# A change to a kernel

A Trainium2 kernel in raw Bass. Each change is traced through the code before it is run; then its result is given, and at the end why.

## The inputs

From the reference program:

~~~python
kernel_name = 'mk_adaln_d1_jaxref_r4_82917f'
_drawn_inputs = setup_inputs
def setup_inputs(seed: int=0):
    np.random.seed(seed)
    _w = jnp.asarray
    def _L0_attn_setup():
        import jax, jax.numpy as jnp
        import numpy as np
        B, S, DIN, DIM = (1, 1024, 256, 256)
        NH, NKV = (16, 4)
        HD = DIM // NH
        GS = NH // NKV
        key = jax.random.key(seed)
        ks = jax.random.split(key, 5)
        def w(k, shape, fan_in):
            return jax.random.normal(k, shape, jnp.float32) * fan_in ** (-0.5)
        return {'x': jax.random.normal(ks[0], (B, S, DIN), jnp.float32), 'wq': w(ks[1], (DIM, DIN), DIN), 'wk': w(ks[2], (NKV * HD, DIN), DIN), 'wv': w(ks[3], (NKV * HD, DIN), DIN), 'wo': w(ks[4], (DIM, DIM), DIM)}
    _L0_attn_in = _L0_attn_setup()
    def _L0_ffn_setup():
        import jax, jax.numpy as jnp
        import numpy as np
        HIDDEN = 256
        INTER = 1024
        key = jax.random.key(seed)
        k1, k2, k3, k4, k5 = jax.random.split(key, 5)
        hidden_states = jax.random.normal(k1, (4, 512, HIDDEN), dtype=jnp.float32)
        W1 = jax.random.normal(k2, (HIDDEN, INTER), dtype=jnp.float32) * (1.0 / np.sqrt(HIDDEN))
        b1 = jax.random.normal(k3, (INTER,), dtype=jnp.float32) * 0.02
        W2 = jax.random.normal(k4, (INTER, HIDDEN), dtype=jnp.float32) * (1.0 / np.sqrt(INTER))
        b2 = jax.random.normal(k5, (HIDDEN,), dtype=jnp.float32) * 0.02
        return {'hidden_states': hidden_states, 'W1': W1, 'b1': b1, 'W2': W2, 'b2': b2}
    _L0_ffn_in = _L0_ffn_setup()
    _L0_c = _w((lambda *s: np.random.randn(*s).astype(np.float32) * 0.05)(2, 256))
    _L0_wmod = _w((lambda *s: np.random.randn(*s).astype(np.float32) * 0.05)(256, 6 * 256) * 256 ** (-0.5))
    _d = {'L0_attn_x': _L0_attn_in['x'], 'L0_attn_wq': _L0_attn_in['wq'], 'L0_attn_wk': _L0_attn_in['wk'], 'L0_attn_wv': _L0_attn_in['wv'], 'L0_attn_wo': _L0_attn_in['wo'], 'L0_ffn_W1': _L0_ffn_in['W1'], 'L0_ffn_b1': _L0_ffn_in['b1'], 'L0_ffn_W2': _L0_ffn_in['W2'], 'L0_ffn_b2': _L0_ffn_in['b2'], 'L0_c': _L0_c, 'L0_wmod': _L0_wmod}
    _x0 = _d['L0_attn_x']
    _d['L0_attn_x'] = jax.random.normal(jax.random.fold_in(jax.random.key(seed), 1), (2, 2048, 256), dtype=_x0.dtype)
    del _x0
    return _d
def setup_inputs(seed=0):
    import zlib
    import numpy as np
    out = dict(_drawn_inputs(seed))
    spreads = {}
    factors = {'L0_ffn_b1': 8.0, 'L0_ffn_b2': 8.0}
    for name, (base, spread) in spreads.items():
        noise = np.random.default_rng([zlib.crc32(name.encode()), seed]).standard_normal(out[name].shape)
        drawn = base * np.exp(spread * noise) if base else spread * noise
        out[name] = jnp.asarray(drawn.astype(out[name].dtype))
    for name, factor in factors.items():
        out[name] = (out[name] * factor).astype(out[name].dtype)
    return out
~~~

## The kernel

This version passes the check below. Parts that the changes do not touch are left out, as marked.

~~~python
from contextlib import ExitStack
import numpy as np
import concourse.bass as bass
from concourse import mybir
F32 = mybir.dt.float32
F32R = mybir.dt.float32r
BF16 = mybir.dt.bfloat16
ACT = mybir.ActivationFunctionType
ALU = mybir.AluOpType
AX_X = mybir.AxisListType.X
B, S, D = 2, 2048, 256
HEADS, GROUPS, HD = 16, 4, 16
GH = HEADS // GROUPS
INTER = 1024
EPS = 1e-5
SCALE = float(HD) ** -0.5
P = 128
CHUNK = 512
CT = CHUNK // P
CHUNKS = S // CHUNK
TILES = S // P
DH = D // P
MT = INTER // P
HALF_HEADS = HEADS // DH
Q_PARTS = (0, 0, 0, 1, 1, 2)
K_PARTS = (0, 1, 2, 0, 1, 0)
ROWS = len(Q_PARTS) * HD
SHIFT_ROWS = ROWS + 2
VW = 32
RING = 3
BEGUN = 1
DMA = 16
NEG = -3.0e38
BANKS = 8
MISC = 7
SCORE_BANKS = (0, 1, 2)
MAX_BANKS = (3, 4, 5)
OUT_BANK = 6
SPLIT = ()
PIECES = {"q": DH, "kv": DH, "wo": 2, "up": DH, "down": MT}
LEAD = 2.4
SCALES = 6
PROBS = 3
VALUES = 1.95
XN = 1
def columns(c, j):
    return CHUNK - max(0, j - CT * c) * P
def te_time(step):
    if step[0] == "scores":
        return columns(step[1], step[3])
    if step[0] == "values":
        return 4 * columns(step[1], step[3]) + 100
    if step[0] == "fill":
        return (3 if step[1] in SPLIT else 4) * CHUNK if step[1] in PIECES else 2 * CHUNK
    return 0
def ve_time(step):
    _, c, _, _, i, k = step
    return CHUNK + 64 if k < c else (i + 1) * P + 64
def make_plan():
    def fill(what, c, count):
        return [("fill", what, c, n, p) for n in range(count) for p in range(PIECES.get(what, 1))]
    def maxima(c, g):
        return [("max", c, g, m, i, k) for m in range(GH) for i in range(CT) for k in range(c + 1)]
    def project(c):
        steps = fill("kv", c, 1) + fill("q", c, 1) + [("middle", "kv", c, 0)]
        return steps + fill("q", c, DH)[DH:] + [("middle", "q", c, 0)] + fill("v", c, 1) + [("middle", "q", c, 1)]
    def stats(kind, c):
        return [(kind, c, i) for i in range(CT)]
# ... lines 69 to 73 left out
    def spread(steps, begin, end):
        for n, step in enumerate(steps):
            placed.append((begin + (n + 0.5) * (end - begin) / len(steps), len(placed), step))
# ... lines 77 to 113 left out
    middle, begin = [], 0
# ... lines 115 to 119 left out
        load = sum(ve_time(s) for s in steps)
# ... lines 121 to 128 left out
        begin = stop
    middle += [s for _, _, s in base[begin:]]
    for n in range(SCALES):
        placed_scale = 1 + 2.3 * n
        spot = next(k for k, s in enumerate(middle) if s[0] == "scores" and unit_of[s[1:4]] >= placed_scale)
        middle.insert(spot, ("scale", n))
    middle = [("load", CHUNKS - 1), ("shifts", 1)] + middle
    end = CHUNKS - 1
    maxima_0 = maxima(0, 0)
    loads = [("load", c) for c in range(CHUNKS - 1)]
    rows = [("negmax", 0, 0), ("maxrows", 0, 0)]
    intro = loads + stats("ln1", 0) + fill("mod", 0, 1) + [("shifts", 0)] + stats("xn1", 0) + fill("xT", 0, DH)
    intro += project(0) + fill("gate", 0, B) + [("split_up",)] + maxima_0 + rows
    turn = {}
    for ahead_too in (True, False):
        def ahead(steps):
            return steps if ahead_too else []
        up, down = fill("up", end, MT), fill("down", end, CT // 2)
        steps = ahead(loads + stats("ln1", 0) + [("shifts", 0)]) + [("fill", "oT", *rounds[-1], 0)]
# ... lines 148 to 150 left out
        for n, piece in enumerate(up):
# ... lines 152 to 155 left out
    return intro, middle + turn[True], middle + turn[False]
def ends(step):
    return step[0] == "fill" and step[4] == PIECES.get(step[1], 1) - 1
class Tally:
    def __init__(self, sections, count, base=0, chosen=None):
        self.base, self.upto, total = base, [], []
        for sec, steps in enumerate(sections):
            upto, sum_ = {}, 0
            for step in steps:
                sum_ += count(step) if count else step in chosen[sec]
                upto[step] = sum_
            self.upto.append(upto)
            total.append(sum_)
        self.intro, self.body = total[0], total[1]
    def value(self, sec, b, k):
        if sec == INTRO:
            return self.base + k
        return b * self.body + (self.intro + self.base + k)
    def before(self, sec, b):
        return self.value(sec, b, 0)
    def at(self, sec, b, step, plus=0):
        return self.value(sec, b, self.upto[sec][step] + plus)
INTRO, BODY, LAST = range(3)
def banks(sections):
    found, ring = [], (MISC,) + SCORE_BANKS
    for steps in sections:
        units = [n for n, s in enumerate(steps) if s[0] == "values"]
        here, turn = {}, 0
        for n, step in enumerate(steps):
            if step[0] == "fill" and step[:4] not in here:
                beside = units and n < units[-1]
                here[step[:4]] = MISC if beside else ring[turn % len(ring)]
                turn += not beside
        found.append(here)
    return found
def adaln_block(nc, x, w_q, w_kv, w_o, w_up, b_up, w_down, b_down, cond, w_mod, out):
# ... lines 192 to 196 left out
    def steps(kind, *rest):
        return lambda s: s[:1 + len(rest)] == (kind, *rest)
    def tally(select, by=1, base=0):
        return Tally(sections, lambda s: by if select(s) else 0, base)
    def last_tile(s, *kinds):
        return s[0] in kinds and s[2] == CT - 1
    def splits(s):
        return ends(s) and s[1] in ("q", "kv")
    def column(s):
        return s[3] if s[1] == "q" else DH
    fills = tally(ends, base=BEGUN)
# ... lines 208 to 223 left out
    xns = tally(lambda s: last_tile(s, "xn1", "xn2"))
    projections = tally(splits)
    stacks = [tally(lambda s, n=n: splits(s) and column(s) == n, DMA * len(Q_PARTS), DMA) for n in range(DH + 1)]
    vTs = tally(lambda s: ends(s) and s[1] == "kv")
    oTs = tally(lambda s: ends(s) and s[1] == "oT")
    biases = tally(lambda s: last_tile(s, "xn2"))
    scaled = tally(steps("scale"))
    shifted = [tally(steps("shifts", n)) for n in range(2)]
    with ExitStack() as ctx:
        def sb(name, shape, dt=F32):
            return ctx.enter_context(nc.sbuf_tensor(name, shape, dt))
        def sem(name):
            return ctx.enter_context(nc.semaphore(name))
        psum = ctx.enter_context(nc.psum_tensor("psum", [P, BANKS, CHUNK], F32))
        wq = sb("wq", [P, DH, D])
        wkv = sb("wkv", [P, DH, P])
        wo = sb("wo", [P, DH, D])
        wup = sb("wup", [P, DH, INTER])
        wdown = sb("wdown", [P, MT, D])
        wmod = sb("wmod", [P, DH, 6 * D])
        bup = sb("bup", [P, MT])
        bdown = sb("bdown", [P, D])
        wo_g = sb("wo_g", [P, DH, D])
        wdown_g = sb("wdown_g", [P, MT, D])
        bdown_g = sb("bdown_g", [P, D])
        cnd = sb("cnd", [P, DH, B])
        cnd_e = sb("cnd_e", [P, DH, B])
        cnd_r = sb("cnd_r", [P, DH, B])
# ... lines 252 to 254 left out
        shifts = sb("shifts", [P, 2, 2 * DH])
        gate = sb("gate", [P, B, 2 * D])
# ... lines 257 to 264 left out
        var_eps = sb("var_eps", [P, CT])
        neg_mean = sb("neg_mean", [P, CT])
        rstd = sb("rstd", [P, CT])
        shift = sb("shift", [P, CT])
        xn = sb("xn", [P, CT, D])
        hT = sb("hT", [P, DH, CHUNK])
        part = [sb(f"part{n}", [P, DH + 1, CHUNK], BF16) for n in range(3)]
        rest = sb("rest", [P, DH + 1, CHUNK])
        vT = sb("vT", [GROUPS * HD, CHUNK])
        q_stack = sb("q_stack", [P, 2, HEADS, CHUNK], BF16)
        k_stack = sb("k_stack", [P, GROUPS, S], BF16)
        values = sb("values", [P, TILES, GROUPS, VW])
        scratch = sb("scratch", [P, RING, CHUNK], BF16)
# ... lines 278 to 281 left out
        probs = sb("probs", [P, PROBS, GH, CHUNK])
        o_sb = sb("o_sb", [P, CHUNK])
        inv_sum = sb("inv_sum", [P, CT, GH])
        ctx_tok = sb("ctx_tok", [P, CT, GROUPS, GH * HD])
        ctxT = sb("ctxT", [P, DH, CHUNK])
        relu = sb("relu", [P, MT, CHUNK])
        gate_pos, gate_abs = relu[:, 0, :], relu[:, 1, :]
        s_cond = sem("cond_loaded")
        s_small = sem("biases_loaded")
        s_wmod = sem("wmod_loaded")
        s_wq = sem("wq_loaded")
        s_wffn = sem("wo_wffn_loaded")
        s_x = [sem(f"x_loaded{c}") for c in range(CHUNKS)]
        s_stack = [sem(f"stack_loaded{n}") for n in range(DH + 1)]
        s_negrow = sem("neg_rows_in_stack")
        s_out = [sem(f"out_stored{c}") for c in range(CHUNKS)]
        s_fill = sem("fill_ready")
        s_drained = [sem(f"bank_drained{n}") for n in range(BANKS)]
# ... lines 300 to 315 left out
        s_gate = sem("gate_steps")
        s_scaled = sem("weights_scaled")
        s_ln = sem("ln_steps")
        s_var = sem("var_ready")
        s_rstd = sem("rstd_ready")
        s_xn = sem("xn_ready")
        s_bias = sem("down_bias_added")
        s_hi = sem("high_part_ready")
        s_mid = sem("mid_part_ready")
        s_lo = sem("low_part_ready")
        s_vT = sem("vT_ready")
        s_apart = sem("waits_standing_alone")
        s_inv = sem("inv_sum_ready")
        def unit_columns(c, j):
            return max(0, j - CT * c) * P
        def slices(m, n=P):
            return slice(m * n, (m + 1) * n)
        def fill_end(what, c, n):
            return ("fill", what, c, n, PIECES.get(what, 1) - 1)
        def shape_oT(bank):
            return psum[:, bank, :].rearrange("p (i m v) -> p i m v", i=CT, m=GH)
        def batch_of(sec, b, step):
            ahead = step[0] == "shifts" and step[1] == 0 or step[0] == "ln1" and step[1] == 0 \
                or step[0] == "load" and step[1] < CHUNKS - 1
            return b + 1 if sec == BODY and ahead else b
        def ring_wait(eng, semaphore, tally, sec, b, n):
            eng.wait_ge(semaphore, tally.value(sec, b, max(n + 1, RING)))
        def wait_drained(eng, sec, b, what, c, n):
            bank = bank_in[sec][("fill", what, c, n)]
            eng.wait_ge(s_drained[bank], drains[bank].at(sec, b, fill_end(what, c, n)))
        def wait_filled(eng, sec, b, step):
            eng.wait_ge(s_fill, fills.at(sec, b, step))
        def wait_apart(eng, semaphore, value):
            eng.wait_ge(semaphore, value)
            eng.sem_inc(s_apart, 1)
        block = ctx.enter_context(nc.Block())
        @block.sync
        def _(sp):
            for s in s_out + s_stack + [s_negrow]:
                sp.sem_inc(s, DMA)
            for s in s_drained + [s_fill, s_o]:
                sp.sem_inc(s, BEGUN)
            def emit(sec, b):
                for step in sections[sec]:
                    kind = step[0]
                    if kind == "load":
                        c, of = step[1], batch_of(sec, b, step)
                        sp.wait_ge(s_out[c], 2 * DMA * of + DMA)
                        sp.dma_start(xs[:, c], x[bass.ds(of, 1), slices(c, CHUNK), :]
                                     .rearrange("a (t p) d -> p (a t) d", p=P)).then_inc(s_x[c], DMA)
                    elif splits(step):
                        _, what, c, _, _ = step
                        n = column(step)
                        parts = Q_PARTS if n < DH else K_PARTS
                        for p, written in enumerate((s_hi, s_mid, s_lo)):
                            sp.wait_ge(written, projections.at(sec, b, step))
                            for r in (r for r, q in enumerate(parts) if q == p):
                                if n < DH:
                                    sp.dma_start(q_stack[slices(r, HD), c % 2, slices(n, HALF_HEADS), :],
                                                 part[p][:, n, :]).then_inc(s_stack[n], DMA)
                                else:
                                    sp.dma_start(k_stack[slices(r, HD), :, slices(c, CHUNK)],
                                                 part[p][P // 2:P, n, :]).then_inc(s_stack[n], DMA)
                    elif kind == "maxrows":
                        _, c, g = step
                        sp.wait_ge(s_max_free, frees.at(sec, b, step))
                        sp.dma_start(q_stack[ROWS:SHIFT_ROWS, c % 2, slices(g, GH), :],
                                     neg_rows[:]).then_inc(s_negrow, DMA)
                    elif ends(step) and step[1] == "down":
                        _, _, c, n, _ = step
                        wait_drained(sp, sec, b, "down", c, n)
                        sp.dma_start(out[bass.ds(b, 1), slices(2 * c + n, CHUNK // 2), :]
                                     .rearrange("a (t p) d -> p (a t) d", p=P),
                                     xs[:, c, slices(n, 2), :]).then_inc(s_out[c], DMA)
            emit(INTRO, 0)
            with sp.Fori(0, B - 1) as b:
                emit(BODY, b)
            emit(LAST, B - 1)
            for c in range(CHUNKS):
                sp.wait_ge(s_out[c], 2 * DMA * B + DMA)
        @block.gpsimd
        def _(pool):
# ... lines 398 to 417 left out
            pool.wait_ge(s_silu, 1)
            nc.gpsimd.tensor_copy(silu_rep[:], silu[:].unsqueeze(3).to_broadcast([P, DH, B, P])).then_inc(s_rep, 1)
            def emit(sec, b):
                for step in sections[sec]:
                    kind = step[0]
                    if last_tile(step, "ln1", "ln2"):
                        pool.wait_ge(s_var, norms.at(sec, b, step))
                        nc.gpsimd.tensor_tensor(rstd[:], var_eps[:], mhalf[:], ALU.pow).then_inc(s_rstd, 1)
                        pool.wait_ge(s_rstd, rstds.at(sec, b, step, -1))
                        nc.gpsimd.tensor_tensor(shift[:], neg_mean[:], rstd[:], ALU.mult).then_inc(s_rstd, 1)
                    elif last_tile(step, "xn2"):
                        c = step[1]
                        pool.wait_ge(s_xn, xns.at(sec, b, step))
                        if c == 0:
                            pool.wait_ge(s_scaled, scaled.at(sec, b, ("scale", 1)))
                        nc.gpsimd.tensor_tensor(xs[:, c], xs[:, c],
                                                bdown_g[:].unsqueeze(1).to_broadcast([P, CT, D]),
                                                ALU.add).then_inc(s_bias, 1)
                    elif kind == "scale":
                        n = step[1]
                        if n == 0:
                            pool.wait_ge(s_gate, 5 * B)
                            pool.wait_ge(s_wffn, 3 * DMA)
                            pool.wait_ge(s_small, 2 * DMA)
                            wait_apart(pool, s_fill, fills.before(sec, b))
                        ga, gb = (gate[:, bass.ds(b, 1), slices(k, D)] for k in range(2))
                        if n == 0:
                            nc.gpsimd.tensor_tensor(wo_g[:], wo[:], ga.to_broadcast([P, DH, D]),
                                                    ALU.mult).then_inc(s_scaled, 1)
                        elif n == 1:
                            nc.gpsimd.tensor_tensor(bdown_g[:].unsqueeze(1), bdown[:].unsqueeze(1), gb,
                                                    ALU.mult).then_inc(s_scaled, 1)
                        else:
                            k = slices(n - 2, MT // (SCALES - 2))
                            nc.gpsimd.tensor_tensor(wdown_g[:, k, :], wdown[:, k, :],
                                                    gb.to_broadcast([P, MT // (SCALES - 2), D]),
                                                    ALU.mult).then_inc(s_scaled, 1)
                    elif splits(step):
                        n = column(step)
                        pool.wait_ge(s_mid, projections.at(sec, b, step))
                        nc.gpsimd.tensor_tensor(part[2][:, n, :], rest[:, n, :], part[1][:, n, :],
                                                ALU.subtract).then_inc(s_lo, 1)
                    elif kind == "scores" and step[1:4] in diagonal and step[4] % 2:
                        _, c, g, j, h = step
                        u, first = unit_no[(c, g, j)], unit_columns(c, j)
                        wait_apart(pool, s_exp, exps.at(sec, b, step))
                        p = probs[:, u % PROBS, h - 1:h + 1, first:first + P]
                        nc.gpsimd.affine_select(out=p, in_=p, compare_op=ALU.is_ge, fill=0.0, base=0,
                                                pattern=[[0, 2], [1, P]],
                                                channel_multiplier=-1).then_inc(s_masked, 1)
            emit(INTRO, 0)
            with pool.Fori(0, B - 1) as b:
                emit(BODY, b)
            emit(LAST, B - 1)
        @block.scalar
        def _(act):
            for k in range(DH):
                act.dma_start(cnd[:, k, :], cond[slices(k), :]).then_inc(s_cond, DMA)
            act.dma_start(wmod[:], w_mod.rearrange("(k p) n -> p k n", p=P)).then_inc(s_wmod, DMA)
            for w, src, done in ((wq, w_q, s_wq), (wkv, w_kv, s_wq), (wo, w_o, s_wffn),
                                 (wup, w_up, s_wffn), (wdown, w_down, s_wffn)):
                act.dma_start(w[:], src.rearrange("(k p) n -> p k n", p=P)).then_inc(done, DMA)
            act.dma_start(bup[:], b_up).then_inc(s_small, DMA)
            act.dma_start(bdown[:], b_down.partition_broadcast(P)).then_inc(s_small, DMA)
            act.sem_inc(s_exp, RING)
            act.wait_ge(s_cond, DH * DMA)
            nc.scalar.activation(cnd_e[:], cnd[:], ACT.Exp, scale=-1.0).then_inc(s_cexp, 1)
            def split_high(sec, b, step, n):
                act.wait_ge(s_stack[n], stacks[n].at(sec, b, step, -DMA * len(Q_PARTS)))
                wait_filled(act, sec, b, step)
                bank = bank_in[sec][step[:4]]
                nc.scalar.activation(part[0][:, n, :], psum[:, bank, :], ACT.Copy).then_inc(s_hi, 1)
            def emit(sec, b):
                for step in sections[sec]:
                    kind = step[0]
                    if kind == "scores":
                        _, c, g, j, h = step
                        u, first = unit_no[(c, g, j)], unit_columns(c, j)
                        n = u * GH + h
                        act.wait_ge(s_scores, scores.at(sec, b, step))
                        nc.scalar.activation(probs[:, u % PROBS, h, first:], psum[:, SCORE_BANKS[n % RING], first:],
                                             ACT.Exp, scale=SCALE).then_inc(s_exp, 1)
                    elif kind in ("xn1", "xn2"):
                        _, c, i = step
                        if i == 0:
                            act.wait_ge(s_rstd, rstds.at(sec, b, ("ln" + kind[2], c, CT - 1)))
                            act.wait_ge(s_fill, fills.at(sec, b, step))
                        last = nc.scalar.activation(xn[:, i, :], xs[:, c, i, :], ACT.Identity,
                                                    scale=rstd[:, i:i + 1], bias=shift[:, i:i + 1])
                        if i == CT - 1:
                            last.then_inc(s_xn, 1)
                    elif kind == "values" and step[3] == CT * (step[1] + 1) - 1:
                        act.wait_ge(s_pv, rounds.at(sec, b, step))
                        nc.scalar.activation(o_sb[:], psum[:, OUT_BANK, :], ACT.Copy).then_inc(s_o, 1)
                    elif kind == "middle":
                        _, what, c, n = step
                        wait_drained(act, sec, b, what, c, n)
                        n = n if what == "q" else DH
                        nc.scalar.activation(part[1][:, n, :], rest[:, n, :], ACT.Copy).then_inc(s_mid, 1)
                    if not ends(step):
                        continue
                    _, what, c, n, _ = step
                    bank = bank_in[sec][step[:4]]
                    src, done = psum[:, bank, :], s_drained[bank]
                    if what in ("xT", "hT"):
                        norm = ("xT", "hT").index(what)
                        if c == 0:
                            act.wait_ge(s_shifts[norm], shifted[norm].at(sec, b, ("shifts", norm)))
                        wait_filled(act, sec, b, step)
                        nc.scalar.activation(hT[:, n, :], src, ACT.Identity, scale=shifts[:, norm, DH + n:DH + n + 1],
                                             bias=shifts[:, norm, n:n + 1]).then_inc(done, 1)
                    elif what == "q":
                        split_high(sec, b, step, n)
                    elif what == "kv":
                        wait_filled(act, sec, b, step)
                        nc.scalar.activation(vT[:], psum[0:P // 2, bank, :], ACT.Copy).then_inc(s_vT, 1)
                        split_high(sec, b, step, DH)
                    elif what == "ctxT":
                        wait_filled(act, sec, b, step)
                        nc.scalar.activation(ctxT[:, n, :], src, ACT.Copy).then_inc(done, 1)
                    elif what == "up":
                        wait_filled(act, sec, b, step)
                        nc.scalar.activation(relu[:, n, :], src, ACT.Relu, bias=bup[:, n:n + 1]).then_inc(done, 1)
            emit(INTRO, 0)
            with act.Fori(0, B - 1) as b:
# ... lines 543 to 545 left out
        def _(dve):
            dve.sem_inc(s_max_free, RING)
            pair_of_ones = float(np.array([0x3F803F80], np.uint32).view(np.float32)[0])
            nc.vector.memset(k_stack[ROWS:SHIFT_ROWS, :, :].bitcast(F32), pair_of_ones).then_inc(s_const, 1)
            def emit(sec, b):
                for step in sections[sec]:
# ... lines 552 to 576 left out
                    elif kind == "maxrows":
                        _, c, g = step
                        n = maxes.upto[sec][step] - 1
                        dve.wait_ge(s_negrow, negrows.at(sec, b, step, -DMA))
                        dve.wait_ge(s_max_ready, maxes.at(sec, b, step))
                        nc.vector.tensor_copy(neg_rows[:], psum[:].bitcast(BF16)[0:2 * GH * CT, MAX_BANKS[n % RING], 0:P])\
                            .then_inc(s_max_free, 1)
                    elif kind in ("ln1", "ln2"):
                        _, c, i = step
                        if kind == "ln1":
                            dve.wait_ge(s_x[c], DMA * batch_of(sec, b, step) + DMA)
                        else:
                            wait_drained(dve, sec, b, "wo", c, i // 2)
                        last = nc.vector.bn_stats(stats[:, i, :], xs[:, c, i, :])
                        if i == CT - 1:
                            last.then_inc(s_ln, 1)
                            wait_apart(dve, s_ln, lns.at(sec, b, step, -2))
                            for t in range(CT):
                                last = nc.vector.bn_aggr(mv[:, t, :], stats[:, t, :])
                            last.then_inc(s_ln, 1)
                            dve.wait_ge(s_ln, lns.at(sec, b, step, -1))
                            nc.vector.tensor_scalar(neg_mean[:], mv[:, :, 0], -1.0, None, ALU.mult).then_inc(s_ln, 1)
                            nc.vector.tensor_scalar(var_eps[:], mv[:, :, 1], EPS, None, ALU.add).then_inc(s_var, 1)
                    elif kind == "shifts":
                        norm = step[1]
                        if sec == INTRO:
                            dve.wait_ge(s_mod, 2)
                        elif norm == 0:
                            wait_drained(dve, sec, b, "xT", CHUNKS - 1, DH - 1)
                        else:
                            bank = bank_in[BODY][("fill", "hT", CHUNKS - 1, DH - 1)]
                            dve.wait_ge(s_drained[bank], drains[bank].before(sec, b))
                        dve.sem_inc(s_apart, 1)
                        nc.vector.tensor_copy(shifts[:, norm, :].unsqueeze(2),
# ... lines 611 to 641 left out
                    elif splits(step):
                        n = column(step)
                        dve.wait_ge(s_hi, projections.at(sec, b, step))
                        nc.vector.tensor_tensor(rest[:, n, :], psum[:, bank, :], part[0][:, n, :],
                                                ALU.subtract).then_inc(done, 1)
                    elif what == "v":
                        wait_filled(dve, sec, b, step)
                        nc.vector.tensor_copy(values[:, slices(c, CT), :, 0:HD],
                                              psum[:, bank, 0:CT * GROUPS * HD]
                                              .rearrange("p (t g d) -> p t g d", t=CT, g=GROUPS)).then_inc(done, 1)
                    elif what == "oT":
                        o = shape_oT(bank)
                        wait_filled(dve, sec, b, step)
                        nc.vector.reciprocal(inv_sum[:], o[:, :, :, HD]).then_inc(s_inv, 1)
                        dve.wait_ge(s_inv, oTs.at(sec, b, step))
                        nc.vector.tensor_tensor(ctx_tok[:, :, n, :].rearrange("p i (m d) -> p i m d", m=GH),
                                                o[:, :, :, 0:HD],
                                                inv_sum[:].unsqueeze(3).to_broadcast([P, CT, GH, HD]),
                                                ALU.mult).then_inc(done, 1)
                    elif what in ("wo", "down"):
                        if what == "down":
                            dve.wait_ge(s_bias, biases.at(sec, b, ("xn2", c, CT - 1)))
                        wait_filled(dve, sec, b, step)
                        to = xs[:, c, slices(n, 2), :]
                        nc.vector.tensor_tensor(to, psum[:, bank, :].rearrange("p (t d) -> p t d", t=2), to,
                                                ALU.add).then_inc(done, 1)
            emit(INTRO, 0)
            with dve.Fori(0, B - 1) as b:
                emit(BODY, b)
            emit(LAST, B - 1)
        @block.tensor
        def _(pe):
            pe.wait_ge(s_const, 7)
            pe.wait_ge(s_wmod, DMA)
            def emit(sec, b):
                for step in sections[sec]:
                    kind = step[0]
                    if kind == "scores":
                        _, c, g, j, h = step
                        first = unit_columns(c, j)
                        n = scores.upto[sec][step] - 1
                        if n == 0:
                            for bank in SCORE_BANKS:
                                pe.wait_ge(s_drained[bank], drains[bank].before(sec, b))
                        if j == 0 and h == 0:
                            pe.wait_ge(s_negrow, negrows.before(sec, b) if c == g == 0
                                       else negrows.at(sec, b, ("maxrows", c, g)))
                        ring_wait(pe, s_exp, scores, sec, b, n)
                        nc.tensor.matmul(psum[:, SCORE_BANKS[n % RING], first:], k_stack[0:SHIFT_ROWS, g, slices(j)],
                                         q_stack[0:SHIFT_ROWS, c % 2, GH * g + h, first:],
                                         start=True, stop=True).then_inc(s_scores, 1)
                    elif kind == "values":
                        _, c, g, j = step
                        u, first = unit_no[(c, g, j)], unit_columns(c, j)
                        if j == 0:
                            pe.wait_ge(s_o, outs.value(sec, b, GROUPS * c + g))
                        if j == 0 and c > 0:
                            wait_drained(pe, sec, b, "v", c, 0)
# ... lines 700 to 738 left out
                    if piece == 0:
                        pe.wait_ge(s_drained[bank], drains[bank].at(sec, b, fill_end(what, c, n), -1))
                    if what == "mod":
                        pe.wait_ge(s_silu, 1)
                        for col, (which, half) in enumerate((w, h) for w in (0, 1, 3, 4) for h in range(DH)):
                            for k in range(DH):
                                last = nc.tensor.matmul(to[:, slices(col, B)], wmod[:, k, slices(which * DH + half)],
                                                        silu[:, k, :], start=(k == 0), stop=(k == DH - 1))
                    elif what == "gate":
                        pe.wait_ge(s_rep, 1)
                        for col, which in enumerate((2, 5)):
                            for k in range(DH):
# ... lines 751 to 753 left out
                    elif what in ("xT", "hT"):
                        pe.wait_ge(s_xn, xns.at(sec, b, ("xn1" if what == "xT" else "xn2", c, CT - 1)))
                        for i in range(CT):
                            last = nc.tensor.transpose(to[:, slices(i)], xn[:, i, slices(n)], ident[:])
                    elif what in ("q", "kv"):
                        if what == "kv":
                            wait_drained(pe, sec, b, "xT", c, piece)
                        if what == "kv" and sec == INTRO:
                            pe.wait_ge(s_wq, 2 * DMA)
                        w = wq[:, piece, slices(n)] if what == "q" else wkv[:, piece, :]
                        last = nc.tensor.matmul(to, w, hT[:, piece, :], start=(piece == 0), stop=(piece == DH - 1))
                    elif what == "v":
                        wait_apart(pe, s_vT, vTs.at(sec, b, fill_end("kv", c, 0)))
                        for i in range(CT):
                            last = nc.tensor.transpose(to[:, slices(i, GROUPS * HD)], vT[:, slices(i)],
                                                       ident[0:GROUPS * HD, 0:GROUPS * HD])
                    elif what == "oT":
                        pe.wait_ge(s_o, outs.value(sec, b, GROUPS * c + n + 1))
                        for i in range(CT):
                            last = nc.tensor.transpose(to[:, slices(i)], o_sb[:, slices(i)], ident[:])
                    elif what == "ctxT":
                        wait_drained(pe, sec, b, "oT", c, GROUPS - 1)
                        for i in range(CT):
                            last = nc.tensor.transpose(to[:, slices(i)],
                                                       ctx_tok[:, i].rearrange("p g d -> p (g d)")[:, slices(n)],
                                                       ident[:])
                    elif what == "wo":
                        if c == 0 and n == 0 and piece == 0:
                            pe.wait_ge(s_scaled, scaled.at(sec, b, ("scale", 0)))
                        for k in range(DH):
                            if n == 0 and piece == 0:
                                wait_drained(pe, sec, b, "ctxT", c, k)
                            last = nc.tensor.matmul(to[:, slices(piece, D)], ctxT[:, k, slices(2 * n + piece)],
                                                    wo_g[:, k, :], start=(k == 0), stop=(k == DH - 1))
                    elif what == "up":
                        if n == 0:
                            wait_drained(pe, sec, b, "hT", c, piece)
                        last = nc.tensor.matmul(to, wup[:, piece, slices(n)], hT[:, piece, :],
                                                start=(piece == 0), stop=(piece == DH - 1))
                    elif what == "down":
                        if c == 0 and n == 0 and piece == 0:
                            pe.wait_ge(s_scaled, scaled.at(sec, b, ("scale", SCALES - 1)))
                        i, quarter = divmod(piece, MT // 2)
                        for k in range(2 * quarter, 2 * quarter + 2):
                            if n == i == 0:
                                wait_drained(pe, sec, b, "up", c, k)
                            last = nc.tensor.matmul(to[:, slices(i, D)], relu[:, k, slices(2 * n + i)],
                                                    wdown_g[:, k, :], start=(k == 0), stop=(k == MT - 1))
                    if ends(step):
                        last.then_inc(s_fill, 1)
            emit(INTRO, 0)
            with pe.Fori(0, B - 1) as b:
                emit(BODY, b)
            emit(LAST, B - 1)
def kernel(L0_attn_x, L0_attn_wq, L0_attn_wk, L0_attn_wv, L0_attn_wo, L0_ffn_W1, L0_ffn_b1, L0_ffn_W2, L0_ffn_b2,
# ... lines 809 to 811 left out
    def by_channel(w, heads):
        return w.reshape(heads, HD, D).transpose(1, 0, 2).reshape(heads * HD, D)
    wq = np.asarray(L0_attn_wq).reshape(DH, HALF_HEADS * HD, D)
    w_q = np.concatenate([by_channel(w, HALF_HEADS) for w in wq], 0).T
    w_kv = np.concatenate([np.asarray(L0_attn_wv), by_channel(np.asarray(L0_attn_wk), GROUPS)], 0).T
# ... lines 817 to 824 left out
    args = [nc.dram_tensor(name, a.shape, mybir.dt.from_np(a.dtype), kind="ExternalInput").ap()
            for name, a in arrays.items()]
    out = nc.dram_tensor("out", (B, S, D), F32, kind="ExternalOutput").ap()
# ... lines 828 to 831 left out
~~~

## The check

Each version is built for the chip and then run in the instruction-level simulator with its race detector on. The run must end, and the outputs must be finite and agree with the reference within bounds. A version can fail by a data race, a semaphore race, a deadlock, NaN or inf, wrong values, a read of memory that it has not written, or a refusal by the build. The simulator fills memory that was never written with NaN and refuses most reads of bytes that still belong to an earlier tile.

## Change 1, to the kernel above

~~~diff
--- before.py
+++ after.py
@@ -36,7 +36,7 @@
 SCORE_BANKS = (0, 1, 2)
 MAX_BANKS = (3, 4, 5)
 OUT_BANK = 6
-SPLIT = ()
+SPLIT = ("q", "kv", "up")
 PIECES = {"q": DH, "kv": DH, "wo": 2, "up": DH, "down": MT}
 LEAD = 2.4
 SCALES = 6
@@ -132,13 +132,13 @@
         placed_scale = 1 + 2.3 * n
         spot = next(k for k, s in enumerate(middle) if s[0] == "scores" and unit_of[s[1:4]] >= placed_scale)
         middle.insert(spot, ("scale", n))
-    middle = [("load", CHUNKS - 1), ("shifts", 1)] + middle
+    middle = [("load", CHUNKS - 1), ("load_back",), ("shifts", 1)] + middle
     end = CHUNKS - 1
     maxima_0 = maxima(0, 0)
     loads = [("load", c) for c in range(CHUNKS - 1)]
     rows = [("negmax", 0, 0), ("maxrows", 0, 0)]
     intro = loads + stats("ln1", 0) + fill("mod", 0, 1) + [("shifts", 0)] + stats("xn1", 0) + fill("xT", 0, DH)
-    intro += project(0) + fill("gate", 0, B) + [("split_up",)] + maxima_0 + rows
+    intro += [("split", "qkv")] + project(0) + fill("gate", 0, B) + [("split", "up")] + maxima_0 + rows
     turn = {}
     for ahead_too in (True, False):
         def ahead(steps):
@@ -227,6 +227,7 @@
     vTs = tally(lambda s: ends(s) and s[1] == "kv")
     oTs = tally(lambda s: ends(s) and s[1] == "oT")
     biases = tally(lambda s: last_tile(s, "xn2"))
+    hs = tally(lambda s: ends(s) and s[1] in ("xT", "hT"))
     scaled = tally(steps("scale"))
     shifted = [tally(steps("shifts", n)) for n in range(2)]
     with ExitStack() as ctx:
@@ -235,14 +236,10 @@
         def sem(name):
             return ctx.enter_context(nc.semaphore(name))
         psum = ctx.enter_context(nc.psum_tensor("psum", [P, BANKS, CHUNK], F32))
-        wq = sb("wq", [P, DH, D])
-        wkv = sb("wkv", [P, DH, P])
-        wo = sb("wo", [P, DH, D])
-        wup = sb("wup", [P, DH, INTER])
-        wdown = sb("wdown", [P, MT, D])
-        wmod = sb("wmod", [P, DH, 6 * D])
+        wq = [sb(f"wq{n}", [P, DH, D], F32R) for n in range(2)]
+        wkv = [sb(f"wkv{n}", [P, DH, P], F32R) for n in range(2)]
+        wup = [sb(f"wup{n}", [P, DH, INTER], F32R) for n in range(2)]
         bup = sb("bup", [P, MT])
-        bdown = sb("bdown", [P, D])
         wo_g = sb("wo_g", [P, DH, D])
         wdown_g = sb("wdown_g", [P, MT, D])
         bdown_g = sb("bdown_g", [P, D])
@@ -268,6 +265,7 @@
         shift = sb("shift", [P, CT])
         xn = sb("xn", [P, CT, D])
         hT = sb("hT", [P, DH, CHUNK])
+        h_parts = [sb(f"h_part{n}", [P, DH, CHUNK], F32R) for n in range(2)]
         part = [sb(f"part{n}", [P, DH + 1, CHUNK], BF16) for n in range(3)]
         rest = sb("rest", [P, DH + 1, CHUNK])
         vT = sb("vT", [GROUPS * HD, CHUNK])
@@ -285,12 +283,17 @@
         ctx_tok = sb("ctx_tok", [P, CT, GROUPS, GH * HD])
         ctxT = sb("ctxT", [P, DH, CHUNK])
         relu = sb("relu", [P, MT, CHUNK])
-        gate_pos, gate_abs = relu[:, 0, :], relu[:, 1, :]
+        wmod = relu[:, 0:6, :].rearrange("p m n -> p (m n)").rearrange("p (k n) -> p k n", k=DH)
+        gate_pos, gate_abs = relu[:, 6, :], relu[:, 7, :]
+        wup_raw = probs[:, 0].rearrange("p h n -> p (h n)").rearrange("p (k n) -> p k n", k=DH)
+        wq_raw = probs[:, 1, 0].rearrange("p (k n) -> p k n", k=DH)
+        wkv_raw = probs[:, 1, 1, 0:DH * P].rearrange("p (k n) -> p k n", k=DH)
         s_cond = sem("cond_loaded")
-        s_small = sem("biases_loaded")
+        s_small = sem("bup_loaded")
         s_wmod = sem("wmod_loaded")
         s_wq = sem("wq_loaded")
-        s_wffn = sem("wo_wffn_loaded")
+        s_wup = sem("wup_loaded")
+        s_wback = sem("w_back_loaded")
         s_x = [sem(f"x_loaded{c}") for c in range(CHUNKS)]
         s_stack = [sem(f"stack_loaded{n}") for n in range(DH + 1)]
         s_negrow = sem("neg_rows_in_stack")
@@ -319,6 +322,10 @@
         s_var = sem("var_ready")
         s_rstd = sem("rstd_ready")
         s_xn = sem("xn_ready")
+        s_h_hi = sem("h_high_part_ready")
+        s_h = sem("h_parts_ready")
+        s_w_hi = sem("weight_high_part_ready")
+        s_w = sem("weight_parts_ready")
         s_bias = sem("down_bias_added")
         s_hi = sem("high_part_ready")
         s_mid = sem("mid_part_ready")
@@ -348,6 +355,8 @@
         def wait_apart(eng, semaphore, value):
             eng.wait_ge(semaphore, value)
             eng.sem_inc(s_apart, 1)
+        def split_weights(which):
+            return [(wkv, wkv_raw), (wq, wq_raw)] if which == "qkv" else [(wup, wup_raw)]
         block = ctx.enter_context(nc.Block())
         @block.sync
         def _(sp):
@@ -358,7 +367,12 @@
             def emit(sec, b):
                 for step in sections[sec]:
                     kind = step[0]
-                    if kind == "load":
+                    if kind == "load_back":
+                        sp.wait_ge(s_fill, fills.before(sec, b))
+                        sp.dma_start(wo_g[:], w_o.rearrange("(k p) n -> p k n", p=P)).then_inc(s_wback, DMA)
+                        sp.dma_start(bdown_g[:], b_down.partition_broadcast(P)).then_inc(s_wback, DMA)
+                        sp.dma_start(wdown_g[:], w_down.rearrange("(k p) n -> p k n", p=P)).then_inc(s_wback, DMA)
+                    elif kind == "load":
                         c, of = step[1], batch_of(sec, b, step)
                         sp.wait_ge(s_out[c], 2 * DMA * of + DMA)
                         sp.dma_start(xs[:, c], x[bass.ds(of, 1), slices(c, CHUNK), :]
@@ -437,19 +451,17 @@
                         n = step[1]
                         if n == 0:
                             pool.wait_ge(s_gate, 5 * B)
-                            pool.wait_ge(s_wffn, 3 * DMA)
-                            pool.wait_ge(s_small, 2 * DMA)
-                            wait_apart(pool, s_fill, fills.before(sec, b))
+                            wait_apart(pool, s_wback, 3 * DMA * b + 3 * DMA)
                         ga, gb = (gate[:, bass.ds(b, 1), slices(k, D)] for k in range(2))
                         if n == 0:
-                            nc.gpsimd.tensor_tensor(wo_g[:], wo[:], ga.to_broadcast([P, DH, D]),
+                            nc.gpsimd.tensor_tensor(wo_g[:], wo_g[:], ga.to_broadcast([P, DH, D]),
                                                     ALU.mult).then_inc(s_scaled, 1)
                         elif n == 1:
-                            nc.gpsimd.tensor_tensor(bdown_g[:].unsqueeze(1), bdown[:].unsqueeze(1), gb,
+                            nc.gpsimd.tensor_tensor(bdown_g[:].unsqueeze(1), bdown_g[:].unsqueeze(1), gb,
                                                     ALU.mult).then_inc(s_scaled, 1)
                         else:
                             k = slices(n - 2, MT // (SCALES - 2))
-                            nc.gpsimd.tensor_tensor(wdown_g[:, k, :], wdown[:, k, :],
+                            nc.gpsimd.tensor_tensor(wdown_g[:, k, :], wdown_g[:, k, :],
                                                     gb.to_broadcast([P, MT // (SCALES - 2), D]),
                                                     ALU.mult).then_inc(s_scaled, 1)
                     elif splits(step):
@@ -473,12 +485,9 @@
         def _(act):
             for k in range(DH):
                 act.dma_start(cnd[:, k, :], cond[slices(k), :]).then_inc(s_cond, DMA)
-            act.dma_start(wmod[:], w_mod.rearrange("(k p) n -> p k n", p=P)).then_inc(s_wmod, DMA)
-            for w, src, done in ((wq, w_q, s_wq), (wkv, w_kv, s_wq), (wo, w_o, s_wffn),
-                                 (wup, w_up, s_wffn), (wdown, w_down, s_wffn)):
-                act.dma_start(w[:], src.rearrange("(k p) n -> p k n", p=P)).then_inc(done, DMA)
+            for w, src, done in ((wmod, w_mod, s_wmod), (wq_raw, w_q, s_wq), (wkv_raw, w_kv, s_wq), (wup_raw, w_up, s_wup)):
+                act.dma_start(w, src.rearrange("(k p) n -> p k n", p=P)).then_inc(done, DMA)
             act.dma_start(bup[:], b_up).then_inc(s_small, DMA)
-            act.dma_start(bdown[:], b_down.partition_broadcast(P)).then_inc(s_small, DMA)
             act.sem_inc(s_exp, RING)
             act.wait_ge(s_cond, DH * DMA)
             nc.scalar.activation(cnd_e[:], cnd[:], ACT.Exp, scale=-1.0).then_inc(s_cexp, 1)
@@ -509,6 +518,10 @@
                     elif kind == "values" and step[3] == CT * (step[1] + 1) - 1:
                         act.wait_ge(s_pv, rounds.at(sec, b, step))
                         nc.scalar.activation(o_sb[:], psum[:, OUT_BANK, :], ACT.Copy).then_inc(s_o, 1)
+                    elif kind == "split":
+                        act.wait_ge(*(s_wq, 2 * DMA) if step[1] == "qkv" else (s_wup, DMA))
+                        for parts, raw in split_weights(step[1]):
+                            nc.scalar.activation(parts[0][:], raw, ACT.Copy).then_inc(s_w_hi, 1)
                     elif kind == "middle":
                         _, what, c, n = step
                         wait_drained(act, sec, b, what, c, n)
@@ -526,6 +539,8 @@
                         wait_filled(act, sec, b, step)
                         nc.scalar.activation(hT[:, n, :], src, ACT.Identity, scale=shifts[:, norm, DH + n:DH + n + 1],
                                              bias=shifts[:, norm, n:n + 1]).then_inc(done, 1)
+                        wait_drained(act, sec, b, what, c, n)
+                        nc.scalar.activation(h_parts[0][:, n, :], hT[:, n, :], ACT.Copy).then_inc(s_h_hi, 1)
                     elif what == "q":
                         split_high(sec, b, step, n)
                     elif what == "kv":
@@ -597,6 +612,11 @@
                             dve.wait_ge(s_ln, lns.at(sec, b, step, -1))
                             nc.vector.tensor_scalar(neg_mean[:], mv[:, :, 0], -1.0, None, ALU.mult).then_inc(s_ln, 1)
                             nc.vector.tensor_scalar(var_eps[:], mv[:, :, 1], EPS, None, ALU.add).then_inc(s_var, 1)
+                    elif kind == "split":
+                        for n, (parts, raw) in enumerate(split_weights(step[1])):
+                            dve.wait_ge(s_w_hi, n + 1 if step[1] == "qkv" else 3)
+                            nc.vector.tensor_tensor(parts[1][:], raw, parts[0][:].bitcast(F32),
+                                                    ALU.subtract).then_inc(s_w, 1)
                     elif kind == "shifts":
                         norm = step[1]
                         if sec == INTRO:
@@ -658,6 +678,10 @@
                                                 o[:, :, :, 0:HD],
                                                 inv_sum[:].unsqueeze(3).to_broadcast([P, CT, GH, HD]),
                                                 ALU.mult).then_inc(done, 1)
+                    elif what in ("xT", "hT"):
+                        dve.wait_ge(s_h_hi, hs.at(sec, b, step))
+                        nc.vector.tensor_tensor(h_parts[1][:, n, :], hT[:, n, :], h_parts[0][:, n, :].bitcast(F32),
+                                                ALU.subtract).then_inc(s_h, 1)
                     elif what in ("wo", "down"):
                         if what == "down":
                             dve.wait_ge(s_bias, biases.at(sec, b, ("xn2", c, CT - 1)))
@@ -673,6 +697,10 @@
         def _(pe):
             pe.wait_ge(s_const, 7)
             pe.wait_ge(s_wmod, DMA)
+            def split_product(to, w, h, start, stop):
+                nc.tensor.matmul(to, w[0], h[0], start=start, stop=False)
+                nc.tensor.matmul(to, w[1], h[0], start=False, stop=False)
+                return nc.tensor.matmul(to, w[0], h[1], start=False, stop=stop)
             def emit(sec, b):
                 for step in sections[sec]:
                     kind = step[0]
@@ -757,11 +785,11 @@
                             last = nc.tensor.transpose(to[:, slices(i)], xn[:, i, slices(n)], ident[:])
                     elif what in ("q", "kv"):
                         if what == "kv":
-                            wait_drained(pe, sec, b, "xT", c, piece)
+                            pe.wait_ge(s_h, hs.at(sec, b, fill_end("xT", c, piece)))
                         if what == "kv" and sec == INTRO:
-                            pe.wait_ge(s_wq, 2 * DMA)
-                        w = wq[:, piece, slices(n)] if what == "q" else wkv[:, piece, :]
-                        last = nc.tensor.matmul(to, w, hT[:, piece, :], start=(piece == 0), stop=(piece == DH - 1))
+                            pe.wait_ge(s_w, 2)
+                        w = [w[:, piece, slices(n)] for w in (wq if what == "q" else wkv)]
+                        last = split_product(to, w, [h[:, piece, :] for h in h_parts], piece == 0, piece == DH - 1)
                     elif what == "v":
                         wait_apart(pe, s_vT, vTs.at(sec, b, fill_end("kv", c, 0)))
                         for i in range(CT):
@@ -787,9 +815,10 @@
                                                     wo_g[:, k, :], start=(k == 0), stop=(k == DH - 1))
                     elif what == "up":
                         if n == 0:
-                            wait_drained(pe, sec, b, "hT", c, piece)
-                        last = nc.tensor.matmul(to, wup[:, piece, slices(n)], hT[:, piece, :],
-                                                start=(piece == 0), stop=(piece == DH - 1))
+                            pe.wait_ge(s_h, hs.at(sec, b, fill_end("hT", c, piece)))
+                            pe.wait_ge(s_w, 3)
+                        last = split_product(to, [w[:, piece, slices(n)] for w in wup],
+                                             [h[:, piece, :] for h in h_parts], piece == 0, piece == DH - 1)
                     elif what == "down":
                         if c == 0 and n == 0 and piece == 0:
                             pe.wait_ge(s_scaled, scaled.at(sec, b, ("scale", SCALES - 1)))
~~~

### Trace

1. The diff, in order.
- `SPLIT` gains q, kv and up; it feeds `te_time` only.
- `make_plan`: `("load_back",)` enters `middle`; `("split", "qkv")` and `("split", "up")` enter the intro.
- A tally `hs` is added.
- `wq`, `wkv`, `wup` become pairs of F32R buffers; `wo`, `wdown`, `wmod`, `bdown` are dropped; `h_parts` is added.
- `wmod` becomes a view of `relu`, the raw weights views of `probs`; the gate scratch moves to `relu[:, 6]` and `relu[:, 7]`.
- `s_small` is renamed; `s_wup`, `s_wback`, `s_h_hi`, `s_h`, `s_w_hi`, `s_w` are new.
- sync: three reload DMAs per batch.
- gpsimd: scales in place; two DMA waits and the fill wait go.
- scalar: new load list, weight split, high part of h.
- vector: low parts of weights and h.
- tensor: `split_product` and new waits.

2. Shapes of the views. `relu[:, 0:6, :]` holds 3072 fp32, equal to 2 x 1536 for `wmod`. `probs[:, 0]` holds 2048, equal to 2 x 1024. `probs[:, 1, 0]` holds 512, equal to 2 x 256, and `0:DH * P` is 256, equal to 2 x 128. All fit. Space: 34 KiB leave and 30 KiB arrive per partition, so the total shrinks.

3. Can a relu output overwrite `wmod` while PE still reads it? The mod and gate matmuls are intro fills. The first `relu[:, n, :]` write follows `wait_filled` of an up fill, later in PE order, and the Trainium skill's TensorE page states that matmuls start and complete in program order. The load itself is covered by `pe.wait_ge(s_wmod, DMA)`. Closed.

4. Can `probs` be overwritten before the splits read the raw weights? ACT waits `s_wq` 32 or `s_wup` 16 before reading. DVE subtracts `wup_raw` before its intro negmax and maxrows work. The first exp waits `s_scores`; its matmul waits `s_negrow` at `negrows.before(sec, b)`, whose DMA waits `s_max_free` from that later DVE work, on a queue the skill calls strict FIFO. Unit 1 follows as well. No overlap is found.

5. Weight counts. ACT raises `s_w_hi` to 1 (wkv), 2 (wq), 3 (wup). DVE waits 1, 2, then 3, and raises `s_w` to 1, 2, 3. PE waits 2 before intro kv, and q follows kv; up waits 3. Each semaphore has one incrementing engine. The counts agree.

6. Parts of h. Per xT or hT fill, ACT writes `hT[:, n, :]`, waits its own `done`, writes `h_parts[0]` and increments `s_h_hi`; DVE waits that and increments `s_h`. In the intro, xT 0 and xT 1 give 1 and 2, and the kv pieces wait for 1 and 2. The last section uses the same tally at b = 1. Could the next chunk's ACT write race the DVE read? It waits on a transpose fill issued after PE matmuls that already waited for both `s_h` values, so the DVE reads and the PE reads are both over. Closed by `pe.wait_ge(s_h, ...)` and `wait_filled`.

7. Operands. Stationary and moving are both F32R in `split_product`; the DVE subtractions have SBUF operands and read the high part bitcast to F32. The accumulation starts only at piece 0's first product and stops at the last product of piece 1. In place `tensor_tensor` on gpsimd has equal input and output patterns. Nothing illegal appears.

8. Reload, b = 0: sync waits for the intro fills, then three DMAs bring `s_wback` to 48; pool waits 3 * 16 * 0 + 48 = 48. At b = 1 the wait is 96. Are the old users finished at b = 1? PE readers of `wo_g` and `wdown_g` are covered by `fills.before`. Pool reads `bdown_g` in xn2 for chunk 3, which no fill obviously follows. But sync has already executed `wait_drained(sp, sec, b, "down", c, n)` for that chunk, whose DVE add waited `s_bias`. Pool consumed the 48 before wo could run, so the second round cannot meet the first wait. This closes.

9. Waits that left with the gpsimd block: `s_wffn` 3 * DMA, `s_small` 2 * DMA, and `s_fill`. The first covered wo, wup and wdown. Wup is now under `s_wup`, the other two under `s_wback`; `s_fill` moved to sync. The second covered bdown and also `bup`. Bdown is now under `s_wback`. Who covers `bup`?

10. `act.dma_start(bup[:], b_up).then_inc(s_small, DMA)` still writes it. The reader is ACT's `activation(relu[:, n, :], src, ACT.Relu, bias=bup[:, n:n + 1])`, preceded only by `wait_filled`. Formerly pool waited `s_small` for 32 before incrementing `s_scaled`, PE waited that for the first wo fill, and every up fill came later; that chain ordered the load before the relu. Now pool waits `s_gate` and `s_wback`, and neither includes the bup DMA. `s_wup`, waited by ACT in the split, belongs to a different DMA. That both were issued by ACT gives no order: the skill's DMA page says completion is not FIFO per issuing engine and only a DMA's full semaphore count shows its data landed.

11. Could a left-out line wait for it? The ACT `emit` is printed whole, and no added line names `s_small`. Parts of the pool preamble, DVE and PE are left out. An unchanged wait there for 32 would now stop at 16, and one for 16 would earlier have been ambiguous between two DMAs sharing the semaphore. The printed lines leave it unwaited.

12. Weighing. The bup write against the first chunk's relu read is unordered on every schedule, even though in time the load probably lands long before, so values would likely be right and no NaN need appear. The race detector judges order, not luck. The aliasing, in-place reload and new counts all close. The forecast is a data race on `bup`, between its load DMA and ACT's first up activation in the body.

Verdict before the run: it fails with a data race (chance of passing: 10 in 100).

### Result

The version failed with a data race.

~~~text
RaceCondition: Single-core race (core 0)
READ(bup) without proper synchronization with prior op WRITE(bup) that updates bup_loaded to 16, but this READ only waited on bup_loaded >= 0. The prior op is SDMA packets on HWDGE queue of Activation (qActDynamicHW) engines 0,1,2,3,4,5,6,7,8,9,10,11,12,13,14,15 (#6 on engine 0).
Prior Instruction I-1375 : ACT DMACopy out=[dt.float32@bup_set:[[8, 128], [1, 8]]] in=[dt.float32@b_up_set:[[8, 128], [1, 8]]] queue=qActDynamicHW mode=Copy oob_is_err=True cce_op=AluOpType.bypass single_packet=False ant_dge_precooked=True  update:S[bup_loaded]+=16
Current Instruction I-1765 : ACT Activation wait:S[fill_ready]>=34 out=[dt.float32@relu_set:[[4096, 128], [1, 512]]] in=[dt.float32@psum_set+3584:[[4096, 128], [1, 512]], dt.float32@bup_set:[[8, 128], [1, 1]], 1, 0] func=ActivationFunctionType.Relu  update:S[bank_drained7]++1
~~~

## Trying a fix

Step 10 of the trace found this fault. Instruction I-1375 is the `bup` load that takes `bup_loaded` (`s_small`) to 16; I-1765 is the Relu activation, which waits `fill_ready` for 34, a chain that leaves `bup_loaded` at 0. ACT must wait for 16 itself.

~~~diff
--- before.py
+++ after.py
@@ -521,4 +521,6 @@
                     elif kind == "split":
                         act.wait_ge(*(s_wq, 2 * DMA) if step[1] == "qkv" else (s_wup, DMA))
+                        if step[1] == "up":
+                            act.wait_ge(s_small, DMA)
                         for parts, raw in split_weights(step[1]):
                             nc.scalar.activation(parts[0][:], raw, ACT.Copy).then_inc(s_w_hi, 1)
~~~

The up split is an intro step on ACT, so its wait precedes every Relu activation. `s_small` now has one increment, 16, issued by ACT before `emit`; the wait can neither hang nor be overtaken. No space or other count changes. The remaining risk is a fault past the first Relu: the second batch's reload in place, or values from the split products. Recounted, the reload's waits, 48 then 96, hold. Chance of passing: 86 in 100.

The patched version passed the check.

The run confirms that the added wait for `s_small` removes the race; the patched version was not run on a chip. The patch cures the fault and keeps every part of the change. Its price is a little order: the intro's up split on ACT now also waits for the `bup` load. The wait could also stand just before the Relu, in the `what == "up"` branch. The sentence before the patch that ACT must wait itself is too strict: a wait for 16 on another engine also serves, if a chain of semaphores carries it to the Relu, as Pool's wait for 32 did before the change.

## Why change 1 failed

The Trainium skill's DMA page gives the deciding rule: DMAs from one issuing engine do not complete in FIFO order, and of a DMA's semaphore only the full count, not a partial one, shows that its data landed. Before the change, Pool's wait `pool.wait_ge(s_small, 2 * DMA)` protected the read through `s_scaled` and the first wo fill. The change removed that wait and kept the `bup` load.

A chip has the same missing order and could read a stale bias, although the load is issued so early that this is likely rare; not run.

The trace in hindsight. Steps 9 and 10 decided it: listing what left with the Pool waits, then following `bup` to its reader. Both hold. The result settles step 11's doubt about left-out lines. Step 11 slips where it says that no added line names `s_small`: the added `s_small = sem("bup_loaded")` names it, but no added line waits for it. The patched version keeps the aliased views, the in-place reload and the split products, and the check found no fault in them. The likelihood in step 12 that the load lands first on a chip remains not run.

To carry over. When a wait is removed, list every load that its count covered, and find for each one that remains a wait, direct or through a chain of semaphores, that still reaches each of its readers.
